# A change to a kernel

A Trainium2 kernel in raw Bass. Each change is traced through the code before it is run; then its result is given, and at the end why.

## The inputs

From the reference program:

~~~python
kernel_name = 'mk_adj_preln_d2_adj_256_de66d6'
_drawn_inputs = setup_inputs
def setup_inputs(seed: int = 0):
    np.random.seed(seed)
    _w = jnp.asarray
    def _rec_inputs():
        import jax
        import jax.numpy as jnp
        _gk = jax.random.key(seed)
        x = -0.0005146 + 1 * jax.random.normal(jax.random.fold_in(_gk, 1), (8, 2048, 256), jnp.float32)
        _w = (1.0 + jnp.arange(2048, dtype=jnp.float32)) ** -0.5
        _w = _w / _w.mean()
        _pij = jnp.clip(0.015625 * _w[:, None] * _w[None, :], 0.0, 1.0)
        _a = jax.random.uniform(jax.random.fold_in(_gk, 2), (8, 2048, 2048)) < _pij
        adj = _a.astype(jnp.int32)
        return x, adj
    x, adj = _rec_inputs()
    def _L0_gnn_setup():
        import jax, jax.numpy as jnp
        import numpy as np
        B, N, C, OUT, S = (4, 2048, 256, 256, 25)
        DENSITY = 0.008
        key = jax.random.key(seed)
        kA, kX, kW = jax.random.split(key, 3)
        A = jax.random.bernoulli(kA, DENSITY, (B, N, N)).astype(jnp.int32)
        X = jax.random.normal(kX, (B, N, C), dtype=jnp.float32)
        W = jax.random.normal(kW, (2 * C, OUT), dtype=jnp.float32) * np.float32(1.0 / np.sqrt(2 * C))
        b = jnp.zeros((OUT,), dtype=jnp.float32)
        return {'A': A, 'X': X, 'W': W, 'b': b}
    _L0_gnn_all = _L0_gnn_setup()
    _L0_gnn_in = {k: v for k, v in _L0_gnn_all.items() if k in ('W', 'b', )}
    del _L0_gnn_all
    def _L1_gnn_setup():
        import jax, jax.numpy as jnp
        import numpy as np
        NEG_BIG = -9000000000000000.0
        ALPHA = 0.2
        key = jax.random.key(seed)
        k1, k2, k3, k4 = jax.random.split(key, 4)
        B, N, Fin, Fout = (8, 2048, 256, 256)
        h = jax.random.normal(k1, (B, N, Fin), dtype=jnp.float32)
        adj = jax.random.randint(k2, (B, N, N), 0, 2, dtype=jnp.int32)
        limW = 1.414 * np.sqrt(6.0 / (Fin + Fout))
        W = jax.random.uniform(k3, (Fin, Fout), jnp.float32, -limW, limW)
        lima = 1.414 * np.sqrt(6.0 / (2 * Fout + 1))
        a = jax.random.uniform(k4, (2 * Fout, 1), jnp.float32, -lima, lima)
        return {'h': h, 'adj': adj, 'W': W, 'a': a}
    _L1_gnn_all = _L1_gnn_setup()
    _L1_gnn_in = {k: v for k, v in _L1_gnn_all.items() if k in ('W', 'a', )}
    del _L1_gnn_all
    return {
        "x": x,
        "adj": adj,
        "L0_gnn_W": _L0_gnn_in["W"],
        "L0_gnn_b": _L0_gnn_in["b"],
        "L1_gnn_W": _L1_gnn_in["W"],
        "L1_gnn_a": _L1_gnn_in["a"],
    }
def setup_inputs(seed=0):
    import zlib
    import numpy as np
    out = dict(_drawn_inputs(seed))
    spreads = {'L0_gnn_b': (0.0, 0.1)}
    factors = {}
    for name, (base, spread) in spreads.items():
        noise = np.random.default_rng([zlib.crc32(name.encode()), seed]).standard_normal(out[name].shape)
        drawn = base * np.exp(spread * noise) if base else spread * noise
        out[name] = jnp.asarray(drawn.astype(out[name].dtype))
    for name, factor in factors.items():
        out[name] = (out[name] * factor).astype(out[name].dtype)
    return out
~~~

## The kernel

This version passes the check below. Parts that the changes do not touch are left out, as marked.

~~~python
from contextlib import ExitStack
import concourse.bass as bass
from concourse import mybir
P = 128
GRAPHS, NODES, CH = 8, 2048, 256
PICKS = 25
TILES_PER_GRAPH = NODES // P
TILES = GRAPHS * TILES_PER_GRAPH
TABLE_ROWS = NODES + 1
TABLE_GRAPHS = 3
ZERO_RUN = (TABLE_GRAPHS - 1) * TABLE_ROWS * CH // P
ROUNDS = (PICKS + 7) // 8
GROUP = 8
GROUPS = NODES // GROUP
TOP = 8 * ROUNDS
NORM_LEAD, UPDATE_LAG, ATTEND_LAG, MULTIPLY_LAG, RESULT_LAG = 18, 2, 18, 19, 20
LN_EPS = 1e-5
NEWTON_STEPS = 3
ROOT_PARTS = 2 + 3 * NEWTON_STEPS
NORM_PARTS = ROOT_PARTS + 3
KEY_PARTS = 5 + 2 * ROUNDS
ROOT_GUESS = 0x5F3759DF
LEAKY_SLOPE = 0.2
NEG_BIG = -9e15
CHUNKS = NODES // 512
PHASES = [
    (0, 2, "np", "np"),
    (2, 4, "npu", "npu"),
    (4, 18, "npu", "npu"),
    (18, 20, "npuca", "npucam"),
    (20, 22, "npucamr", "npucamr"),
    (22, 110, "npucamr", "npucamr"),
    (110, 128, "pucamr", "pucamr"),
    (128, 130, "ucamr", "ucamr"),
    (130, 132, "camr", "amr"),
    (132, 146, "amr", "amr"),
    (146, 148, "mr", "r"),
]
def run_steps(eng, body):
    for first, end, even, odd in PHASES:
        if end - first == 2:
            body(first, 0, even)
            body(first + 1, 1, odd)
            continue
        with eng.Fori(0, (end - first) // 2) as pair:
            body(pair * 2 + first, 0, even)
            body(pair * 2 + (first + 1), 1, odd)
def wait(eng, sem, count):
    if not isinstance(count, int) or count > 0:
        eng.wait_ge(sem, count)
def hold(eng, sem, count):
    eng.wait_ge(sem, count)
    eng.nop(nofuse=True)
def in_slot(tile, slot):
    return (tile - slot) // 2 + 1
def graph_layers(nc, x, adj, w0, b0, w1, a1, out):
    fp32, bf16 = mybir.dt.float32, mybir.dt.bfloat16
    i32, u32 = mybir.dt.int32, mybir.dt.uint32
    ALU = mybir.AluOpType
    ACT = mybir.ActivationFunctionType
    AX = mybir.AxisListType
    x_rows = x.rearrange("g n c -> (g n) c")
    adj_rows = adj.rearrange("g n m -> (g n) m")
    out_rows = out.rearrange("g n c -> (g n) c")
    table = nc.dram_tensor("table", [TABLE_GRAPHS * TABLE_ROWS, CH], fp32, kind="Internal").ap()
    x1_rows = nc.dram_tensor("x1_rows", [GRAPHS * NODES, CH], fp32, kind="Internal").ap()
    def tile_rows(rows, tile):
        return rows[bass.ds(tile * P, P), :]
    def table_tile(tile):
        graph_slot = tile // TILES_PER_GRAPH % TABLE_GRAPHS
        return table[bass.ds(graph_slot * TABLE_ROWS + tile % TILES_PER_GRAPH * P, P), :]
    with ExitStack() as ctx:
        def sb(name, shape, dt=fp32):
            return ctx.enter_context(nc.sbuf_tensor(name, shape, dt))
        def ps(name, shape, dt=fp32):
            return ctx.enter_context(nc.psum_tensor(name, shape, dt))
        def sem(name):
            return ctx.enter_context(nc.semaphore(name))
        def sem2(name):
            return [sem(f"{name}{i}") for i in range(2)]
        ident = sb("ident", [P, P])
        ident_b = sb("ident_b", [P, P], bf16)
        ones = sb("ones", [P, P])
        byte_w = sb("byte_w", [P, P // GROUP], bf16)
        group_base = sb("group_base", [P, GROUPS])
# ... lines 86 to 90 left out
        w1s = sb("w1s", [P, 2, CH + 1])
        wa = sb("wa", [P, 4])
        w2_bc = sb("w2_bc", [P, 2, P])
        ln_stats = sb("ln_stats", [P, NORM_LEAD, 6])
# ... lines 95 to 102 left out
        x_norm = sb("x_norm", [P, 2, CH])
        h_out = sb("h_out", [P, 2, CH])
        adj_pick = sb("adj_pick", [P, NODES], i32)
        is_nbr = sb("is_nbr", [P, NODES], bf16)
        is_nbr_t = sb("is_nbr_t", [P, TILES_PER_GRAPH, P], bf16)
        group_val = sb("group_val", [P, 2, GROUPS])
        top_val = sb("top_val", [P, TOP])
# ... lines 110 to 116 left out
        rows = sb("rows", [P, 2, PICKS * CH])
        x_upd = sb("x_upd", [P, 2, CH])
        h_upd = sb("h_upd", [P, 2, CH])
        agg = sb("agg", [P, CH])
        ha_t = sb("ha_t", [P, 4, P])
        x1 = sb("x1", [P, 2, CH])
        h2 = sb("h2", [P, CH])
        h2_t = sb("h2_t", [P, 2, P])
        wh = sb("wh", [P, 2 * TILES_PER_GRAPH, CH + 1])
        s1 = sb("s1", [P, 2 * TILES_PER_GRAPH])
        s2 = sb("s2", [P, 2 * NODES])
        adj_att = sb("adj_att", [P, NODES], i32)
        off_mask = sb("off_mask", [P, NODES], bf16)
# ... lines 130 to 138 left out
        zeros = wh[:].rearrange("p t c -> p (t c)")[:, 0:ZERO_RUN]
        first_x = rows[:, 0, 0:NORM_LEAD * CH].rearrange("p (t c) -> p t c", c=CH)
        first_h = rows[:, 1, 0:NORM_LEAD * CH].rearrange("p (t c) -> p t c", c=CH)
        a_bc, a_prod = e[:, 0, 0:2 * CH], e[:, 0, 2 * CH:3 * CH]
        ident_zero = e[:, 1, 0:P]
        group_base_i = adj_pick[:, 0:GROUPS]
        table_base_i = adj_pick[:, GROUPS:GROUPS + 9]
        update_ps = ps("update_ps", [P, 512])
        y_ps, wh_ps, s2_ps = update_ps[:, 0:CH], update_ps[:, 0:CH + 1], update_ps[:, CH + 128:CH + 256]
        nbr_ps = [ps(f"nbr_ps{i}", [P, 8, P], bf16) for i in range(2)]
        byte_ps = ps("byte_ps", [P, 512])
        pt_ps = [ps(f"pt_ps{i}", [P, 4, P]) for i in range(2)]
        att_ps = ps("att_ps", [P, 512])
        weights_loaded, x_first_loaded = sem("weights_loaded"), [sem(f"x_first_loaded{i}") for i in range(3)]
        pool_made, dve_consts_made, wa_made = sem("pool_made"), sem("dve_consts_made"), sem("wa_made")
        ident_made, first_shift_made = sem("ident_made"), sem("first_shift_made")
        zeros_made, zero_stored = sem("zeros_made"), sem("zero_stored")
        x_norm_loaded, adj_pick_loaded, x_upd_loaded = sem2("x_norm_loaded"), sem("adj_pick_loaded"), sem2("x_upd_loaded")
        h_upd_loaded, adj_att_loaded, x1_att_loaded = sem2("h_upd_loaded"), sem("adj_att_loaded"), sem2("x1_att_loaded")
        rows_loaded = sem2("rows_loaded")
        h_stored, x1_stored, result_stored = sem2("h_stored"), sem2("x1_stored"), sem2("result_stored")
        dve_done = sem("dve_done")
        ln_shift_made, h_made = sem("ln_shift_made"), sem("h_made")
        nbr_made, nbr_ps_made, nbr_t_made, byte_made = sem("nbr_made"), sem("nbr_ps_made"), sem("nbr_t_made"), sem("byte_made")
        vals_made, picks_made = sem("vals_made"), sem("picks_made")
        agg_made, ha_ps_made, ha_t_made, y_made = sem("agg_made"), sem("ha_ps_made"), sem("ha_t_made"), sem("y_made")
        x1_made, h2_made, h2_ps_made, h2_t_made = sem("x1_made"), sem("h2_made"), sem("h2_ps_made"), sem("h2_t_made")
        wh_ps_made, s2_made = sem("wh_ps_made"), sem("s2_made")
        s2_cur_made, mask_made, masked_made = sem("s2_cur_made"), sem("mask_made"), sem("masked_made")
# ... lines 168 to 172 left out
        def _(sp):
            third = NORM_LEAD // 3
            for i, loaded in enumerate(x_first_loaded):
                sp.dma_start(first_x[:, i * third:(i + 1) * third, :],
                             x_rows[i * third * P:(i + 1) * third * P, :].rearrange("(t p) c -> p t c", p=P)
                             ).then_inc(loaded, 16)
            sp.dma_start(w1s[:, :, 0:CH], w1.rearrange("(k p) o -> p k o", p=P)).then_inc(weights_loaded, 16)
            sp.dma_start(a_bc, a1.rearrange("n a -> a n").broadcast_to([P, 2 * CH])).then_inc(weights_loaded, 16)
            sp.dma_start(w0_sb[:], w0.rearrange("(k p) o -> p k o", p=P)).then_inc(weights_loaded, 16)
            sp.dma_start(b0_sb[:], b0.rearrange("(a n) -> a n", a=1)).then_inc(weights_loaded, 16)
            sp.wait_ge(zeros_made, 1)
            sp.dma_start(table[NODES:TABLE_ROWS, :], zeros[0:1, 0:CH]).then_inc(zero_stored, 16)
            others = table[TABLE_ROWS:TABLE_GRAPHS * TABLE_ROWS, :].rearrange("r c -> (r c)")
            sp.dma_start(others.rearrange("(p f) -> p f", p=P), zeros).then_inc(zero_stored, 16)
            def step(k, slot, stages):
                nrm, upd, att = k + NORM_LEAD, k - UPDATE_LAG, k - ATTEND_LAG
                if "p" in stages:
                    if isinstance(k, int) and k == 0:
                        sp.wait_ge(dve_consts_made, 2)
                    wait(sp, nbr_made, k)
                    sp.dma_start(adj_pick[:], tile_rows(adj_rows, k)).then_inc(adj_pick_loaded, 16)
                if "a" in stages:
                    wait(sp, mask_made, att)
                    sp.dma_start(adj_att[:], tile_rows(adj_rows, att)).then_inc(adj_att_loaded, 16)
                if "u" in stages:
                    wait(sp, x1_made, upd - 1)
                    sp.dma_start(x_upd[:, slot, :], tile_rows(x_rows, upd)).then_inc(x_upd_loaded[slot], 16)
                    wait(sp, ha_ps_made, upd - 1)
                    wait(sp, h_stored[slot], in_slot(upd, slot) * 16)
                    sp.dma_start(h_upd[:, slot, :], table_tile(upd)).then_inc(h_upd_loaded[slot], 16)
                if "a" in stages:
                    wait(sp, result_made, att - 1)
                    wait(sp, x1_stored[slot], in_slot(att, slot) * 16)
                    sp.dma_start(x1_att[:, slot, :], tile_rows(x1_rows, att)).then_inc(x1_att_loaded[slot], 16)
                if "n" in stages:
                    wait(sp, h_made, nrm - 1)
                    sp.dma_start(x_norm[:, slot, :], tile_rows(x_rows, nrm)).then_inc(x_norm_loaded[slot], 16)
            run_steps(sp, step)
            for stored in (*h_stored, *x1_stored, *result_stored):
                sp.wait_ge(stored, TILES // 2 * 16)
            sp.wait_ge(zero_stored, 32)
        @block.gpsimd
        def _(pool):
            pool.memset(ident_zero, 0.0).then_inc(pool_made, 1)
            pool.memset(ones[:], 1.0).then_inc(pool_made, 1)
            pool.memset(byte_w[:], 0.0).then_inc(pool_made, 1)
            pool.iota(group_base_i, [[-GROUPS, GROUPS]], base=GROUPS * GROUPS, channel_multiplier=0).then_inc(pool_made, 1)
            pool.iota(table_base_i, [[0, 3], [TABLE_ROWS, TABLE_GRAPHS]], base=NODES,
                      channel_multiplier=0).then_inc(pool_made, 1)
            pool.iota(group_off[:], [[0, TOP], [1, GROUP]], base=0, channel_multiplier=0).then_inc(pool_made, 1)
            for o in range(GROUP):
                pool.memset(group_bits[:, :, o:o + 1], 1 << (GROUP - 1 - o)).then_inc(pool_made, 1)
            pool.wait_ge(pool_made, 14)
            pool.affine_select(out=ident[:], in_=ident_zero, compare_op=ALU.not_equal, fill=1.0, base=0,
                               pattern=[[-1, P]], channel_multiplier=1).then_inc(pool_made, 1)
            for o in range(GROUP):
                pool.affine_select(out=byte_w[:], in_=byte_w[:], compare_op=ALU.not_equal,
                                   fill=float(1 << (GROUP - 1 - o)), base=-o,
                                   pattern=[[-GROUP, P // GROUP]], channel_multiplier=1).then_inc(pool_made, 1)
                pool.wait_ge(pool_made, 16 + o)
            pool.wait_ge(zero_stored, 32)
            def step(k, slot, stages):
                if "p" in stages:
                    graph = k // TILES_PER_GRAPH
                    for stored in h_stored:
                        pool.wait_ge(stored, (graph + 1) * (TILES_PER_GRAPH // 2 * 16))
                    if isinstance(k, int) and k == 1:
                        for stored in h_stored:
                            pool.wait_ge(stored, NORM_LEAD // 2 * 16)
                    wait(pool, agg_made, k - 1)
                    hold(pool, picks_made, k + 1)
                    for i in range(PICKS):
                        pool.indirect_dma_start(
                            out=rows[:, slot, i * CH:(i + 1) * CH], out_offset=None, in_=table,
                            in_offset=bass.IndirectOffsetOnAxis(ap=picks[:, slot, i:i + 1], axis=0),
                        ).then_inc(rows_loaded[slot], 16)
            run_steps(pool, step)
        @block.vector
        def _(dve):
            dones = [0]
            def done(instruction):
                instruction.then_inc(dve_done, 1)
                dones[0] += 1
                return dones[0]
            def after(count):
                dve.wait_ge(dve_done, count)
            def restart():
                after(dones[0])
                dve.sem_clear(dve_done)
                dones[0] = 0
            def norm_root(part, scale, columns):
                var, root, err = ln_var[:, columns], ln_root[:, columns], ln_err[:, columns]
                if part == 0:
# ... lines 266 to 272 left out
                    return dve.scalar_tensor_tensor(err, err, -0.5, var, ALU.mult, ALU.mult)
                return dve.scalar_tensor_tensor(scale if part == ROOT_PARTS - 1 else root, err, 1.5, root,
                                                ALU.add, ALU.mult)
            dve.memset(zeros, 0.0).then_inc(zeros_made, 1)
            for tile in range(NORM_LEAD):
                if tile % (NORM_LEAD // 3) == 0:
                    dve.wait_ge(x_first_loaded[tile // (NORM_LEAD // 3)], 16)
                last = dve.bn_stats(ln_stats[:, tile, :], first_x[:, tile, :])
            after(done(last))
# ... lines 282 to 286 left out
            dve.scalar_tensor_tensor(first_shift[:], ln_mv[:, :, 0], -1.0, first_scale[:], ALU.mult,
                                     ALU.mult).then_inc(first_shift_made, 1)
            dve.wait_ge(pool_made, 23)
            dve.tensor_copy(group_base[:], group_base_i).then_inc(dve_consts_made, 1)
            dve.tensor_copy(table_base[:], table_base_i).then_inc(dve_consts_made, 1)
            dve.tensor_copy(ident_b[:], ident[:]).then_inc(dve_consts_made, 1)
            dve.wait_ge(weights_loaded, 64)
            for half in range(2):
                for k in range(2):
                    n = 2 * half + k
                    after(done(dve.tensor_tensor(a_prod, w1s[:, k, 0:CH], a_bc[:, half * CH:(half + 1) * CH], ALU.mult)))
                    after(done(dve.tensor_reduce(out=wa[:, n:n + 1], in_=a_prod, axis=AX.X, op=ALU.add)))
            for k in range(2):
                dve.tensor_copy(w1s[:, k, CH:CH + 1], wa[:, k:k + 1]).then_inc(dve_consts_made, 1)
                dve.tensor_scalar(w2_bc[:, k, :], ones[:], wa[:, 2 + k:3 + k], None,
                                  ALU.mult).then_inc(dve_consts_made, 1)
            dve.wait_ge(zero_stored, 32)
            dve.memset(wh[:, :, CH:CH + 1], 1.0).then_inc(dve_consts_made, 1)
            dve.wait_ge(dve_consts_made, 8)
            restart()
            def step(k, slot, stages):
                nrm, upd, att, res = k + NORM_LEAD, k - UPDATE_LAG, k - ATTEND_LAG, k - RESULT_LAG
                if "p" in stages:
                    wait(dve, nbr_ps_made, k * 2)
                    dve.wait_ge(adj_pick_loaded, (k + 1) * 16)
                    dve.tensor_scalar(is_nbr[:], adj_pick[:], 0, None, ALU.not_equal).then_inc(nbr_made, 1)
                if "r" in stages:
                    dve.wait_ge(att_made, res + 1)
                    inv = done(dve.reciprocal(inv_sum[:], att_ps[:, CH:CH + 1]))
                if "a" in stages:
                    dve.wait_ge(adj_att_loaded, (att + 1) * 16)
                    dve.tensor_scalar(off_mask[:], adj_att[:], 0, NEG_BIG, ALU.is_le,
                                      ALU.mult).then_inc(mask_made, 1)
                if "r" in stages:
                    dve.wait_ge(x1_att_loaded[slot], in_slot(res, slot) * 16)
                    wait(dve, result_stored[slot], (in_slot(res, slot) - 1) * 16)
                    after(inv)
                    dve.scalar_tensor_tensor(result[:, slot, :], att_ps[:, 0:CH], inv_sum[:], x1_att[:, slot, :],
                                             ALU.mult, ALU.add).then_inc(result_made, 1)
                def maximum(part):
                    quarter = slice(part * CH // 4, (part + 1) * CH // 4)
                    return dve.tensor_reduce(
                        out=agg[:, quarter], in_=rows[:, slot, :].rearrange("p (k c) -> p c k", c=CH)[:, quarter, :],
                        axis=AX.X, op=ALU.max)
                if "u" in stages:
                    dve.wait_ge(rows_loaded[slot], in_slot(upd, slot) * (PICKS * 16))
                    wait(dve, ha_ps_made, upd)
                    maximum(0)
                    maximum(1)
                if "p" in stages:
                    dve.wait_ge(byte_made, k + 1)
                    based = done(dve.scalar_tensor_tensor(group_val[:, 1, :], byte_ps[:, 0:GROUPS], 0.0, group_base[:],
                                                          ALU.is_gt, ALU.mult))
                if "u" in stages:
                    maximum(2)
                if "p" in stages:
                    after(based)
                    dve.tensor_tensor(group_val[:, 0, :], group_val[:, 1, :], byte_ps[:, 0:GROUPS],
                                      ALU.add).then_inc(vals_made, 1)
                if "u" in stages:
                    maximum(3).then_inc(agg_made, 1)
                if "a" in stages:
                    dve.wait_ge(mask_made, att + 1)
                    wait(dve, pt_ps_made, (att - 1) * CHUNKS)
                    if "c" in stages:
                        dve.wait_ge(s2_cur_made, att + 1)
                    dve.nop(nofuse=True)
                    dve.tensor_tensor_reduce(out=e[:, slot, :], in0=s2_cur[:], in1=off_mask[:], scale=1.0,
                                             scalar=-3.0e38, op0=ALU.add, op1=ALU.max,
                                             accum_out=row_max[:]).then_inc(masked_made, 1)
                if "p" in stages:
                    hold(dve, vals_made, k + 1)
                    for n in range(ROUNDS):
                        eight = top_val[:, 8 * n:8 * n + 8]
                        now, then = group_val[:, n % 2, :], group_val[:, 1 - n % 2, :]
                        grouped = done(dve.max(eight, now))
                        if n < ROUNDS - 1:
                            after(grouped)
                            after(done(dve.match_replace(then, eight, now, 0.0)))
                if "a" in stages:
                    dve.wait_ge(masked_made, att + 1)
                    pre = done(dve.tensor_scalar(neg_pre[:], row_max[:], s1[:, bass.ds(att % (2 * TILES_PER_GRAPH), 1)],
                                                 -1.0, ALU.add, ALU.mult))
                    dve.wait_ge(pre_made, att + 1)
                    dve.scalar_tensor_tensor(e[:, slot, :], e[:, slot, :], LEAKY_SLOPE, e[:, slot, :], ALU.mult, ALU.max)
                    wait(dve, prob_made, att - 1)
                    after(pre)
                    dve.scalar_tensor_tensor(neg_max[:, slot:slot + 1], neg_pre[:], LEAKY_SLOPE, neg_pre[:], ALU.mult,
                                             ALU.min).then_inc(neg_max_made, 1)
                if "n" in stages:
                    dve.wait_ge(x_norm_loaded[slot], in_slot(nrm - NORM_LEAD, slot) * 16)
                    stats = done(dve.bn_stats(ln_stats[:, 0, :], x_norm[:, slot, :]))
                    wait(dve, h_made, nrm - 1)
                if "u" in stages:
                    dve.wait_ge(y_made, upd + 1)
                    dve.wait_ge(x_upd_loaded[slot], in_slot(upd, slot) * 16)
                    wait(dve, x1_stored[slot], (in_slot(upd, slot) - 1) * 16)
                    dve.scalar_tensor_tensor(x1[:, slot, :], y_ps, 0.0, x_upd[:, slot, :], ALU.max,
                                             ALU.add).then_inc(x1_made, 1)
                    wait(dve, h2_made, upd - 1)
                c = slice(0 if "n" in stages else 1, 2 if "u" in stages else 1)
                last_norm = last_key = 0
                def norm_part(part):
                    if part == 0:
                        if "u" not in stages:
                            return stats
                        dve.wait_ge(x1_made, upd + 1)
                        return done(dve.bn_stats(ln_stats[:, 1, :], x1[:, slot, :]))
                    after(last_norm)
                    if part == 1:
                        if "n" in stages:
                            last = dve.bn_aggr(ln_mv[:, 0, :], ln_stats[:, 0, :])
                        if "u" in stages:
                            last = dve.bn_aggr(ln_mv[:, 1, :], ln_stats[:, 1, :])
                        return done(last)
                    if part < NORM_PARTS - 1:
                        return done(norm_root(part - 2, ln_scale[:, slot, c], c))
                    dve.scalar_tensor_tensor(ln_shift[:, slot, c], ln_mv[:, c, 0], -1.0, ln_scale[:, slot, c],
                                             ALU.mult, ALU.mult).then_inc(ln_shift_made, 1)
                def key_part(part):
                    wide = [P, TOP, GROUP]
                    after(last_key)
                    if part == 0:
                        return done(dve.tensor_copy(top_int[:], top_val[:]))
                    if part == 1:
                        return done(dve.tensor_scalar(top_col[:], top_int[:], 8, 3, ALU.logical_shift_right,
                                                      ALU.logical_shift_left))
                    if part == 2:
                        return done(dve.tensor_tensor(nbr_bits[:], top_int[:].unsqueeze(2).broadcast_to(wide),
                                                      group_bits[:], ALU.bitwise_and))
                    if part == 3:
                        return done(dve.tensor_tensor(col_keys[:], top_col[:].unsqueeze(2).broadcast_to(wide),
                                                      group_off[:], ALU.subtract))
                    if part == 4:
                        return done(dve.scalar_tensor_tensor(
                            keys[:, 0, :], nbr_bits[:].rearrange("p t o -> p (t o)"), 0,
                            col_keys[:].rearrange("p t o -> p (t o)"), ALU.not_equal, ALU.mult))
                    if part < KEY_PARTS - 1:
                        n = (part - 5) // 2
                        eight, now, then = top_keys[:, 8 * n:8 * n + 8], keys[:, n % 2, :], keys[:, 1 - n % 2, :]
                        if part % 2 == 1:
                            return done(dve.max(eight, now))
                        return done(dve.match_replace(then, eight, now, 0.0))
                    dve.tensor_scalar(picks[:, slot, :], top_keys[:, 0:PICKS], -1.0,
                                      table_base[:, bass.ds(k // TILES_PER_GRAPH, 1)], ALU.mult,
                                      ALU.add).then_inc(picks_made, 1)
                if "p" in stages:
                    last_key = grouped
                for part in range(max(NORM_PARTS, KEY_PARTS)):
                    if part < KEY_PARTS and "p" in stages:
                        last_key = key_part(part)
                    if part < NORM_PARTS and ("n" in stages or "u" in stages):
                        last_norm = norm_part(part)
                restart()
            run_steps(dve, step)
        @block.scalar
        def _(act):
            act.wait_ge(first_shift_made, 1)
            for tile in range(NORM_LEAD):
                act.activation(first_h[:, tile, :], first_x[:, tile, :], ACT.Relu, bias=first_shift[:, tile:tile + 1],
                               scale=first_scale[:, tile:tile + 1]).then_inc(h_made, 1)
                if tile == TILES_PER_GRAPH:
                    act.wait_ge(zero_stored, 32)
                    for stored in h_stored:
                        act.wait_ge(stored, TILES_PER_GRAPH // 2 * 16)
                act.wait_ge(h_made, tile + 1)
                act.dma_start(table_tile(tile), first_h[:, tile, :]).then_inc(h_stored[tile % 2], 16)
            def step(k, slot, stages):
                nrm, upd, att = k + NORM_LEAD, k - UPDATE_LAG, k - ATTEND_LAG
                mul, res = k - MULTIPLY_LAG, k - RESULT_LAG
                if "p" in stages:
                    for half in range(2):
                        act.wait_ge(nbr_ps_made, k * 2 + half + 1)
                        if half == 0:
                            wait(act, byte_made, k)
                        act.activation(is_nbr_t[:, 8 * half:8 * half + 8, :], nbr_ps[half][:],
                                       ACT.Copy).then_inc(nbr_t_made, 1)
                if "c" in stages:
                    graph = att // TILES_PER_GRAPH
                    act.wait_ge(s2_made, (graph + 1) * TILES_PER_GRAPH)
                    wait(act, masked_made, att)
                    act.activation(s2_cur[:], s2[:, bass.ds(graph % 2 * NODES, NODES)],
                                   ACT.Copy).then_inc(s2_cur_made, 1)
                def copy_chunk(q):
                    act.wait_ge(pt_ps_made, mul * CHUNKS + q + 1)
                    if q == 0:
                        wait(act, att_made, mul)
                    act.activation(prob_t[:, q, :, :], pt_ps[q % 2][:], ACT.Copy).then_inc(pt_made, 1)
                def add_s1():
                    act.wait_ge(masked_made, att + 1)
                    act.activation(e[:, slot, :], e[:, slot, :], ACT.Identity,
                                   bias=s1[:, bass.ds(att % (2 * TILES_PER_GRAPH), 1)]).then_inc(pre_made, 1)
# ... lines 479 to 508 left out
                if "n" in stages:
                    act.wait_ge(ln_shift_made, k + 1)
                    wait(act, h_stored[slot], (in_slot(nrm, slot) - 1) * 16)
                    act.activation(h_out[:, slot, :], x_norm[:, slot, :], ACT.Relu, bias=ln_shift[:, slot, 0:1],
                                   scale=ln_scale[:, slot, 0:1]).then_inc(h_made, 1)
                    act.wait_ge(h_made, nrm + 1)
                    act.dma_start(table_tile(nrm), h_out[:, slot, :]).then_inc(h_stored[slot], 16)
                if "u" in stages:
                    place = upd % (2 * TILES_PER_GRAPH)
                    act.wait_ge(wh_ps_made, upd + 1)
                    act.activation(wh[:, bass.ds(place, 1), 0:CH], wh_ps[:, 0:CH], ACT.Copy)
                    act.activation(s1[:, bass.ds(place, 1)], wh_ps[:, CH:CH + 1], ACT.Copy)
                    act.activation(s2[:, bass.ds(place * P, P)], s2_ps, ACT.Copy).then_inc(s2_made, 1)
            run_steps(act, step)
        @block.tensor
        def _(pe):
            pe.wait_ge(pool_made, 23)
            pe.wait_ge(weights_loaded, 64)
            pe.wait_ge(dve_consts_made, 8)
            def step(k, slot, stages):
                upd, mul = k - UPDATE_LAG, k - MULTIPLY_LAG
                if "p" in stages:
                    pe.wait_ge(nbr_made, k + 1)
                    for half in range(2):
                        wait(pe, nbr_t_made, (k - 1) * 2 + half + 1)
                        for j in range(8):
                            col = (8 * half + j) * P
                            last = pe.transpose(nbr_ps[half][:, j, :], is_nbr[:, col:col + P], ident_b[:])
                        last.then_inc(nbr_ps_made, 1)
                    wait(pe, vals_made, k)
                    pe.wait_ge(nbr_t_made, k * 2 + 2)
                    width = P // GROUP
                    for j in range(TILES_PER_GRAPH):
                        last = pe.matmul(byte_ps[:, j * width:(j + 1) * width], is_nbr_t[:, j, :], byte_w[:],
                                         start=True, stop=True)
                    last.then_inc(byte_made, 1)
                def transpose_chunk(q):
                    wait(pe, pt_made, mul * CHUNKS + q - 1)
                    for j in range(4):
                        col = (4 * q + j) * P
                        last = pe.transpose(pt_ps[q % 2][:, j, :], e[:, 1 - slot, col:col + P], ident[:])
                    last.then_inc(pt_ps_made, 1)
                def multiply_chunk(q):
                    pe.wait_ge(pt_made, mul * CHUNKS + q + 1)
                    for j in range(4):
                        node_tile = 4 * q + j
                        place = mul // TILES_PER_GRAPH % 2 * TILES_PER_GRAPH + node_tile
                        last = pe.matmul(att_ps[:, 0:CH + 1], prob_t[:, q, j, :], wh[:, bass.ds(place, 1), :],
                                         start=node_tile == 0, stop=node_tile == TILES_PER_GRAPH - 1)
                    if q == CHUNKS - 1:
                        last.then_inc(att_made, 1)
                if "m" in stages:
                    pe.wait_ge(prob_made, mul + 1)
                    transpose_chunk(0)
                    wait(pe, result_made, mul)
                    for q in range(1, CHUNKS - 1):
                        transpose_chunk(q)
                        multiply_chunk(q - 1)
                if "u" in stages:
                    wait(pe, s2_made, upd)
                    pe.wait_ge(h_upd_loaded[slot], in_slot(upd, slot) * 16)
                    pe.wait_ge(agg_made, upd + 1)
                    for j in range(4):
                        half = (h_upd[:, slot, :] if j < 2 else agg[:])[:, j % 2 * P:(j % 2 + 1) * P]
                        last = pe.transpose(update_ps[:, j * P:(j + 1) * P], half, ident[:])
                    last.then_inc(ha_ps_made, 1)
                    pe.wait_ge(ha_t_made, upd + 1)
                    for j in range(4):
                        pe.matmul(y_ps, ha_t[:, j, :], w0_sb[:, j, :], start=j == 0, stop=False)
                    pe.matmul(y_ps, ones[0:1, :], b0_sb[:], start=False, stop=True).then_inc(y_made, 1)
                if "m" in stages:
                    transpose_chunk(CHUNKS - 1)
                    multiply_chunk(CHUNKS - 2)
                    multiply_chunk(CHUNKS - 1)
                if "u" in stages:
                    pe.wait_ge(h2_made, upd + 1)
                    for j in range(2):
                        last = pe.transpose(update_ps[:, j * P:(j + 1) * P], h2[:, j * P:(j + 1) * P], ident[:])
                    last.then_inc(h2_ps_made, 1)
                    pe.wait_ge(h2_t_made, upd + 1)
                    for j in range(2):
                        pe.matmul(wh_ps, h2_t[:, j, :], w1s[:, j, :], start=j == 0, stop=j == 1)
# ... lines 591 to 594 left out
_INS = ["x", "adj", "L0_gnn_W", "L0_gnn_b", "L1_gnn_W", "L1_gnn_a"]
def kernel(**inputs):
# ... lines 597 to 601 left out
    for name in _INS:
        array = np.ascontiguousarray(inputs[name])
        arrays[name] = array
        args.append(nc.dram_tensor(name, array.shape, mybir.dt.from_np(array.dtype), kind="ExternalInput").ap())
    out = nc.dram_tensor("out", (GRAPHS, NODES, CH), mybir.dt.float32, kind="ExternalOutput").ap()
# ... lines 607 to 610 left out
~~~

## The check

Each version is built for the chip and then run in the instruction-level simulator with its race detector on. The run must end, and the outputs must be finite and agree with the reference within bounds. A version can fail by a data race, a semaphore race, a deadlock, NaN or inf, wrong values, a read of memory that it has not written, or a refusal by the build. The simulator fills memory that was never written with NaN and refuses most reads of bytes that still belong to an earlier tile. The race detector takes semaphore waits and drains, with what follows from them, as order. Queue order serves between TensorE's matmuls and transposes, except in the row-tile case below; on another engine it does not order a compute instruction's write after an earlier compute instruction's read, whatever the distance. It also counts as data races, when nothing orders them, two engines on one PSUM bank and 32-partition quadrant, reads included; two matmuls from different row tiles of one tiling mode into one bank and quadrant; and two Pool instructions in which different Q7 cores both read or both write the same 16 partitions, the cores being counted from each operand's start partition. A wait on an engine's compute instruction covers its earlier compute instructions. Most reads of SBUF or PSUM bytes last written under another tensor's name are refused, padding included.

## Change 1, to the kernel above

~~~diff
--- before.py
+++ after.py
@@ -13,7 +13,7 @@
 GROUP = 8
 GROUPS = NODES // GROUP
 TOP = 8 * ROUNDS
-NORM_LEAD, UPDATE_LAG, ATTEND_LAG, MULTIPLY_LAG, RESULT_LAG = 18, 2, 18, 19, 20
+NORM_LEAD, UPDATE_LAG, MASK_LAG, ATTEND_LAG, MULTIPLY_LAG, RESULT_LAG = 18, 2, 17, 18, 19, 20
 LN_EPS = 1e-5
 NEWTON_STEPS = 3
 ROOT_PARTS = 2 + 3 * NEWTON_STEPS
@@ -26,14 +26,16 @@
 PHASES = [
     (0, 2, "np", "np"),
     (2, 4, "npu", "npu"),
-    (4, 18, "npu", "npu"),
-    (18, 20, "npuca", "npucam"),
-    (20, 22, "npucamr", "npucamr"),
-    (22, 110, "npucamr", "npucamr"),
-    (110, 128, "pucamr", "pucamr"),
-    (128, 130, "ucamr", "ucamr"),
-    (130, 132, "camr", "amr"),
-    (132, 146, "amr", "amr"),
+    (4, 16, "npu", "npu"),
+    (16, 18, "npu", "npuo"),
+    (18, 20, "npuoca", "npuocam"),
+    (20, 22, "npuocamr", "npuocamr"),
+    (22, 110, "npuocamr", "npuocamr"),
+    (110, 128, "puocamr", "puocamr"),
+    (128, 130, "uocamr", "uocamr"),
+    (130, 132, "ocamr", "oamr"),
+    (132, 144, "oamr", "oamr"),
+    (144, 146, "oamr", "amr"),
     (146, 148, "mr", "r"),
 ]
 def run_steps(eng, body):
@@ -141,8 +143,8 @@
         first_h = rows[:, 1, 0:NORM_LEAD * CH].rearrange("p (t c) -> p t c", c=CH)
         a_bc, a_prod = e[:, 0, 0:2 * CH], e[:, 0, 2 * CH:3 * CH]
         ident_zero = e[:, 1, 0:P]
-        group_base_i = adj_pick[:, 0:GROUPS]
-        table_base_i = adj_pick[:, GROUPS:GROUPS + 9]
+        group_base_i = adj_att[:, 0:GROUPS]
+        table_base_i = adj_att[:, GROUPS:GROUPS + 9]
         update_ps = ps("update_ps", [P, 512])
         y_ps, wh_ps, s2_ps = update_ps[:, 0:CH], update_ps[:, 0:CH + 1], update_ps[:, CH + 128:CH + 256]
         nbr_ps = [ps(f"nbr_ps{i}", [P, 8, P], bf16) for i in range(2)]
@@ -184,16 +186,24 @@
             sp.dma_start(table[NODES:TABLE_ROWS, :], zeros[0:1, 0:CH]).then_inc(zero_stored, 16)
             others = table[TABLE_ROWS:TABLE_GRAPHS * TABLE_ROWS, :].rearrange("r c -> (r c)")
             sp.dma_start(others.rearrange("(p f) -> p f", p=P), zeros).then_inc(zero_stored, 16)
+            def store_first():
+                for tile in range(NORM_LEAD):
+                    if tile == TILES_PER_GRAPH:
+                        sp.wait_ge(zero_stored, 32)
+                        for stored in h_stored:
+                            sp.wait_ge(stored, TILES_PER_GRAPH // 2 * 16)
+                    sp.wait_ge(h_made, tile + 1)
+                    sp.dma_start(table_tile(tile), first_h[:, tile, :]).then_inc(h_stored[tile % 2], 16)
             def step(k, slot, stages):
-                nrm, upd, att = k + NORM_LEAD, k - UPDATE_LAG, k - ATTEND_LAG
-                if "p" in stages:
-                    if isinstance(k, int) and k == 0:
-                        sp.wait_ge(dve_consts_made, 2)
+                nrm, upd, mask, att = k + NORM_LEAD, k - UPDATE_LAG, k - MASK_LAG, k - ATTEND_LAG
+                if "p" in stages:
                     wait(sp, nbr_made, k)
                     sp.dma_start(adj_pick[:], tile_rows(adj_rows, k)).then_inc(adj_pick_loaded, 16)
-                if "a" in stages:
-                    wait(sp, mask_made, att)
-                    sp.dma_start(adj_att[:], tile_rows(adj_rows, att)).then_inc(adj_att_loaded, 16)
+                    if isinstance(k, int) and k == 0:
+                        store_first()
+                if "o" in stages:
+                    wait(sp, mask_made, mask)
+                    sp.dma_start(adj_att[:], tile_rows(adj_rows, mask)).then_inc(adj_att_loaded, 16)
                 if "u" in stages:
                     wait(sp, x1_made, upd - 1)
                     sp.dma_start(x_upd[:, slot, :], tile_rows(x_rows, upd)).then_inc(x_upd_loaded[slot], 16)
@@ -222,6 +232,7 @@
             pool.iota(group_off[:], [[0, TOP], [1, GROUP]], base=0, channel_multiplier=0).then_inc(pool_made, 1)
             for o in range(GROUP):
                 pool.memset(group_bits[:, :, o:o + 1], 1 << (GROUP - 1 - o)).then_inc(pool_made, 1)
+            pool.memset(zeros, 0.0).then_inc(zeros_made, 1)
             pool.wait_ge(pool_made, 14)
             pool.affine_select(out=ident[:], in_=ident_zero, compare_op=ALU.not_equal, fill=1.0, base=0,
                                pattern=[[-1, P]], channel_multiplier=1).then_inc(pool_made, 1)
@@ -273,7 +284,6 @@
                     return dve.scalar_tensor_tensor(err, err, -0.5, var, ALU.mult, ALU.mult)
                 return dve.scalar_tensor_tensor(scale if part == ROOT_PARTS - 1 else root, err, 1.5, root,
                                                 ALU.add, ALU.mult)
-            dve.memset(zeros, 0.0).then_inc(zeros_made, 1)
             for tile in range(NORM_LEAD):
                 if tile % (NORM_LEAD // 3) == 0:
                     dve.wait_ge(x_first_loaded[tile // (NORM_LEAD // 3)], 16)
@@ -290,61 +300,70 @@
             dve.tensor_copy(group_base[:], group_base_i).then_inc(dve_consts_made, 1)
             dve.tensor_copy(table_base[:], table_base_i).then_inc(dve_consts_made, 1)
             dve.tensor_copy(ident_b[:], ident[:]).then_inc(dve_consts_made, 1)
-            dve.wait_ge(weights_loaded, 64)
-            for half in range(2):
+            dve.wait_ge(dve_consts_made, 3)
+            restart()
+            def weight_constants():
+                dve.wait_ge(weights_loaded, 64)
+                for half in range(2):
+                    for k in range(2):
+                        n = 2 * half + k
+                        after(done(dve.tensor_tensor(a_prod, w1s[:, k, 0:CH], a_bc[:, half * CH:(half + 1) * CH], ALU.mult)))
+                        after(done(dve.tensor_reduce(out=wa[:, n:n + 1], in_=a_prod, axis=AX.X, op=ALU.add)))
                 for k in range(2):
-                    n = 2 * half + k
-                    after(done(dve.tensor_tensor(a_prod, w1s[:, k, 0:CH], a_bc[:, half * CH:(half + 1) * CH], ALU.mult)))
-                    after(done(dve.tensor_reduce(out=wa[:, n:n + 1], in_=a_prod, axis=AX.X, op=ALU.add)))
-            for k in range(2):
-                dve.tensor_copy(w1s[:, k, CH:CH + 1], wa[:, k:k + 1]).then_inc(dve_consts_made, 1)
-                dve.tensor_scalar(w2_bc[:, k, :], ones[:], wa[:, 2 + k:3 + k], None,
-                                  ALU.mult).then_inc(dve_consts_made, 1)
-            dve.wait_ge(zero_stored, 32)
-            dve.memset(wh[:, :, CH:CH + 1], 1.0).then_inc(dve_consts_made, 1)
-            dve.wait_ge(dve_consts_made, 8)
-            restart()
+                    dve.tensor_copy(w1s[:, k, CH:CH + 1], wa[:, k:k + 1]).then_inc(dve_consts_made, 1)
+                    dve.tensor_scalar(w2_bc[:, k, :], ones[:], wa[:, 2 + k:3 + k], None,
+                                      ALU.mult).then_inc(dve_consts_made, 1)
+                dve.wait_ge(zero_stored, 32)
+                dve.memset(wh[:, :, CH:CH + 1], 1.0).then_inc(dve_consts_made, 1)
+                dve.wait_ge(dve_consts_made, 8)
             def step(k, slot, stages):
-                nrm, upd, att, res = k + NORM_LEAD, k - UPDATE_LAG, k - ATTEND_LAG, k - RESULT_LAG
+                nrm, upd, mask = k + NORM_LEAD, k - UPDATE_LAG, k - MASK_LAG
+                att, res = k - ATTEND_LAG, k - RESULT_LAG
                 if "p" in stages:
                     wait(dve, nbr_ps_made, k * 2)
                     dve.wait_ge(adj_pick_loaded, (k + 1) * 16)
                     dve.tensor_scalar(is_nbr[:], adj_pick[:], 0, None, ALU.not_equal).then_inc(nbr_made, 1)
+                if isinstance(k, int) and k == 0:
+                    weight_constants()
+                def maximum(part):
+                    quarter = slice(part * CH // 4, (part + 1) * CH // 4)
+                    return dve.tensor_reduce(
+                        out=agg[:, quarter], in_=rows[:, slot, :].rearrange("p (k c) -> p c k", c=CH)[:, quarter, :],
+                        axis=AX.X, op=ALU.max)
+                def group_round(part):
+                    n = part // 2
+                    eight, now, then = top_val[:, 8 * n:8 * n + 8], group_val[:, n % 2, :], group_val[:, 1 - n % 2, :]
+                    if part % 2 == 0:
+                        return done(dve.max(eight, now))
+                    return done(dve.match_replace(then, eight, now, 0.0))
+                def make_mask():
+                    dve.wait_ge(adj_att_loaded, (mask + 1) * 16)
+                    wait(dve, masked_made, mask)
+                    dve.tensor_scalar(off_mask[:], adj_att[:], 0, NEG_BIG, ALU.is_le,
+                                      ALU.mult).then_inc(mask_made, 1)
+                if "u" in stages:
+                    dve.wait_ge(rows_loaded[slot], in_slot(upd, slot) * (PICKS * 16))
+                    wait(dve, ha_ps_made, upd)
+                    for part in range(3):
+                        maximum(part)
+                    maximum(3).then_inc(agg_made, 1)
                 if "r" in stages:
                     dve.wait_ge(att_made, res + 1)
                     inv = done(dve.reciprocal(inv_sum[:], att_ps[:, CH:CH + 1]))
-                if "a" in stages:
-                    dve.wait_ge(adj_att_loaded, (att + 1) * 16)
-                    dve.tensor_scalar(off_mask[:], adj_att[:], 0, NEG_BIG, ALU.is_le,
-                                      ALU.mult).then_inc(mask_made, 1)
+                if "p" in stages:
+                    dve.wait_ge(byte_made, k + 1)
+                    based = done(dve.scalar_tensor_tensor(group_val[:, 1, :], byte_ps[:, 0:GROUPS], 0.0, group_base[:],
+                                                          ALU.is_gt, ALU.mult))
                 if "r" in stages:
                     dve.wait_ge(x1_att_loaded[slot], in_slot(res, slot) * 16)
                     wait(dve, result_stored[slot], (in_slot(res, slot) - 1) * 16)
                     after(inv)
                     dve.scalar_tensor_tensor(result[:, slot, :], att_ps[:, 0:CH], inv_sum[:], x1_att[:, slot, :],
                                              ALU.mult, ALU.add).then_inc(result_made, 1)
-                def maximum(part):
-                    quarter = slice(part * CH // 4, (part + 1) * CH // 4)
-                    return dve.tensor_reduce(
-                        out=agg[:, quarter], in_=rows[:, slot, :].rearrange("p (k c) -> p c k", c=CH)[:, quarter, :],
-                        axis=AX.X, op=ALU.max)
-                if "u" in stages:
-                    dve.wait_ge(rows_loaded[slot], in_slot(upd, slot) * (PICKS * 16))
-                    wait(dve, ha_ps_made, upd)
-                    maximum(0)
-                    maximum(1)
-                if "p" in stages:
-                    dve.wait_ge(byte_made, k + 1)
-                    based = done(dve.scalar_tensor_tensor(group_val[:, 1, :], byte_ps[:, 0:GROUPS], 0.0, group_base[:],
-                                                          ALU.is_gt, ALU.mult))
-                if "u" in stages:
-                    maximum(2)
                 if "p" in stages:
                     after(based)
                     dve.tensor_tensor(group_val[:, 0, :], group_val[:, 1, :], byte_ps[:, 0:GROUPS],
                                       ALU.add).then_inc(vals_made, 1)
-                if "u" in stages:
-                    maximum(3).then_inc(agg_made, 1)
                 if "a" in stages:
                     dve.wait_ge(mask_made, att + 1)
                     wait(dve, pt_ps_made, (att - 1) * CHUNKS)
@@ -356,34 +375,41 @@
                                              accum_out=row_max[:]).then_inc(masked_made, 1)
                 if "p" in stages:
                     hold(dve, vals_made, k + 1)
-                    for n in range(ROUNDS):
-                        eight = top_val[:, 8 * n:8 * n + 8]
-                        now, then = group_val[:, n % 2, :], group_val[:, 1 - n % 2, :]
-                        grouped = done(dve.max(eight, now))
-                        if n < ROUNDS - 1:
-                            after(grouped)
-                            after(done(dve.match_replace(then, eight, now, 0.0)))
+                    grouped = group_round(0)
+                if "o" in stages:
+                    make_mask()
+                if "p" in stages:
+                    after(grouped)
+                    grouped = group_round(1)
                 if "a" in stages:
                     dve.wait_ge(masked_made, att + 1)
                     pre = done(dve.tensor_scalar(neg_pre[:], row_max[:], s1[:, bass.ds(att % (2 * TILES_PER_GRAPH), 1)],
                                                  -1.0, ALU.add, ALU.mult))
+                if "p" in stages:
+                    after(grouped)
+                    grouped = group_round(2)
+                if "n" in stages:
+                    dve.wait_ge(x_norm_loaded[slot], in_slot(nrm - NORM_LEAD, slot) * 16)
+                    wait(dve, h_made, nrm - 1)
+                    stats = done(dve.bn_stats(ln_stats[:, 0, :], x_norm[:, slot, :]))
+                if "p" in stages:
+                    for part in range(3, 2 * ROUNDS - 1):
+                        after(grouped)
+                        grouped = group_round(part)
+                if "u" in stages:
+                    dve.wait_ge(y_made, upd + 1)
+                    dve.wait_ge(x_upd_loaded[slot], in_slot(upd, slot) * 16)
+                    wait(dve, x1_stored[slot], (in_slot(upd, slot) - 1) * 16)
+                    dve.scalar_tensor_tensor(x1[:, slot, :], y_ps, 0.0, x_upd[:, slot, :], ALU.max,
+                                             ALU.add).then_inc(x1_made, 1)
+                    wait(dve, h2_made, upd - 1)
+                def leaky():
                     dve.wait_ge(pre_made, att + 1)
                     dve.scalar_tensor_tensor(e[:, slot, :], e[:, slot, :], LEAKY_SLOPE, e[:, slot, :], ALU.mult, ALU.max)
                     wait(dve, prob_made, att - 1)
                     after(pre)
                     dve.scalar_tensor_tensor(neg_max[:, slot:slot + 1], neg_pre[:], LEAKY_SLOPE, neg_pre[:], ALU.mult,
                                              ALU.min).then_inc(neg_max_made, 1)
-                if "n" in stages:
-                    dve.wait_ge(x_norm_loaded[slot], in_slot(nrm - NORM_LEAD, slot) * 16)
-                    stats = done(dve.bn_stats(ln_stats[:, 0, :], x_norm[:, slot, :]))
-                    wait(dve, h_made, nrm - 1)
-                if "u" in stages:
-                    dve.wait_ge(y_made, upd + 1)
-                    dve.wait_ge(x_upd_loaded[slot], in_slot(upd, slot) * 16)
-                    wait(dve, x1_stored[slot], (in_slot(upd, slot) - 1) * 16)
-                    dve.scalar_tensor_tensor(x1[:, slot, :], y_ps, 0.0, x_upd[:, slot, :], ALU.max,
-                                             ALU.add).then_inc(x1_made, 1)
-                    wait(dve, h2_made, upd - 1)
                 c = slice(0 if "n" in stages else 1, 2 if "u" in stages else 1)
                 last_norm = last_key = 0
                 def norm_part(part):
@@ -437,6 +463,8 @@
                         last_key = key_part(part)
                     if part < NORM_PARTS and ("n" in stages or "u" in stages):
                         last_norm = norm_part(part)
+                    if part == 0 and "a" in stages:
+                        leaky()
                 restart()
             run_steps(dve, step)
         @block.scalar
@@ -445,12 +473,6 @@
             for tile in range(NORM_LEAD):
                 act.activation(first_h[:, tile, :], first_x[:, tile, :], ACT.Relu, bias=first_shift[:, tile:tile + 1],
                                scale=first_scale[:, tile:tile + 1]).then_inc(h_made, 1)
-                if tile == TILES_PER_GRAPH:
-                    act.wait_ge(zero_stored, 32)
-                    for stored in h_stored:
-                        act.wait_ge(stored, TILES_PER_GRAPH // 2 * 16)
-                act.wait_ge(h_made, tile + 1)
-                act.dma_start(table_tile(tile), first_h[:, tile, :]).then_inc(h_stored[tile % 2], 16)
             def step(k, slot, stages):
                 nrm, upd, att = k + NORM_LEAD, k - UPDATE_LAG, k - ATTEND_LAG
                 mul, res = k - MULTIPLY_LAG, k - RESULT_LAG
@@ -523,10 +545,12 @@
         @block.tensor
         def _(pe):
             pe.wait_ge(pool_made, 23)
-            pe.wait_ge(weights_loaded, 64)
-            pe.wait_ge(dve_consts_made, 8)
+            pe.wait_ge(dve_consts_made, 3)
             def step(k, slot, stages):
                 upd, mul = k - UPDATE_LAG, k - MULTIPLY_LAG
+                if isinstance(k, int) and k == UPDATE_LAG:
+                    pe.wait_ge(weights_loaded, 64)
+                    pe.wait_ge(dve_consts_made, 8)
                 if "p" in stages:
                     pe.wait_ge(nbr_made, k + 1)
                     for half in range(2):
@@ -560,10 +584,10 @@
                 if "m" in stages:
                     pe.wait_ge(prob_made, mul + 1)
                     transpose_chunk(0)
+                    transpose_chunk(1)
+                    transpose_chunk(2)
                     wait(pe, result_made, mul)
-                    for q in range(1, CHUNKS - 1):
-                        transpose_chunk(q)
-                        multiply_chunk(q - 1)
+                    multiply_chunk(0)
                 if "u" in stages:
                     wait(pe, s2_made, upd)
                     pe.wait_ge(h_upd_loaded[slot], in_slot(upd, slot) * 16)
@@ -572,14 +596,17 @@
                         half = (h_upd[:, slot, :] if j < 2 else agg[:])[:, j % 2 * P:(j % 2 + 1) * P]
                         last = pe.transpose(update_ps[:, j * P:(j + 1) * P], half, ident[:])
                     last.then_inc(ha_ps_made, 1)
+                if "m" in stages:
+                    transpose_chunk(3)
+                    multiply_chunk(1)
+                if "u" in stages:
                     pe.wait_ge(ha_t_made, upd + 1)
                     for j in range(4):
                         pe.matmul(y_ps, ha_t[:, j, :], w0_sb[:, j, :], start=j == 0, stop=False)
                     pe.matmul(y_ps, ones[0:1, :], b0_sb[:], start=False, stop=True).then_inc(y_made, 1)
                 if "m" in stages:
-                    transpose_chunk(CHUNKS - 1)
-                    multiply_chunk(CHUNKS - 2)
-                    multiply_chunk(CHUNKS - 1)
+                    multiply_chunk(2)
+                    multiply_chunk(3)
                 if "u" in stages:
                     pe.wait_ge(h2_made, upd + 1)
                     for j in range(2):
~~~

### Trace

1. Hunks in order.
- Constants: adds MASK_LAG 17.
- PHASES: a new letter "o"; 4-18 is split at 16, 132-146 at 144.
- `group_base_i`, `table_base_i` move from `adj_pick` to `adj_att`.
- SP: the 18 first h stores (`first_h`, `h_stored`) move here; the wait `dve_consts_made` 2 goes; adj_att loads go one step earlier.
- Pool: memset of `zeros` (in `wh`), `zeros_made`; DVE loses it.
- DVE setup: weight constants move into step 0, after `is_nbr`.
- DVE step: all four maxima come first, the result later, mask for tile k-17, group rounds interleaved, `leaky` inside the norm/key loop.
- ACT: the first-store block goes.
- PE: waits 64 and 8 move to k==2; chunks are reordered over `pt_ps`, `att_ps`, `update_ps`.

2. Stage ranges. "o" first appears at k=17 (odd string of 16-18), mask=0, and last at k=144, mask=127: 128 masks. "a" stays 18..145, "m" 19..146, "r" 20..147, "c" through 130. With "c" and "p" unchanged, every count keeps its base.

3. Does the first adj_att load overwrite the iota bytes before DVE copies them? At k=17 SP has passed `wait(sp, nbr_made, k)` with 17. DVE's increments follow `dve.wait_ge(dve_consts_made, 3)`, which covers both copies. The copies follow `pool_made` 23, which covers the iotas. Both names are `adj_att`, int32. `adj_pick` has no earlier user now, so its dropped wait guarded nothing else.

4. zeros. ZERO_RUN = 2*2049*256/128 = 8196 of 32*257 = 8224 floats. Pool writes and increments `zeros_made`; SP waits 1; both DMAs end in `zero_stored` 32, which DVE awaits before `memset(wh[:, :, CH:CH + 1])`. ACT's first write to `wh` (k=2) follows `wh_ps_made`, and PE waited `dve_consts_made` 8 at the top of k==2. Ordered.

5. Setup order. `dve_consts_made` goes 3, then +4, +1 = 8, all on DVE. `restart()` clears `dve_done` after its own count, and step 0 counts afresh. `first_shift` reads `ln_mv`; step 0 rewrites `ln_mv`. The wait on 3 covers that earlier instruction. `a_prod` is guarded by `after(done(...))`. PE before k=2 uses only `ident_b` and `byte_w`, covered by 3 and 23. The k==2 test sees a Python int, since phases 0-2 and 2-4 are unrolled.

6. First stores. SP at k=0 issues the adj_pick load, then per tile waits `h_made` tile+1. At tile 16 it waits `zero_stored` 32 and both `h_stored` 128, so a Pool wait on 128 cannot be met by tiles 16 or 17. ACT at k=0 waits `h_stored[0]` (10-1)*16 = 144 before issuing tile 18, likewise slot 1, and this also carries `zero_stored` through SP. SP's `h_upd` wait of 16 at k=2 comes after its own 128. No partial-count problem.
Can SP block DVE? ACT's loop needs only `first_shift_made`; DVE posts it before step 0. No cycle.

7. Could Pool's gather at k=0 into `rows[:, 0]` hit ACT's read of `first_x` tile 17? `picks_made` 1 follows `byte_made` 1, which follows `nbr_t_made` 2, an ACT instruction after the whole loop; it covers the earlier ones. At k=1 Pool waits 144 on both before writing over `first_h`.

8. Mask. Middle trip k=50: mask=33, att=32. SP waits `mask_made` 33 (adj_att tiles 0..32 have been read), loads tile 33. DVE runs TTR for 32, then `make_mask` waits `masked_made` 33, then overwrites `off_mask`. The TTR at k=51 waits `mask_made` 34. At k=17 the masked wait is 0 and off_mask has no reader. Closed.

9. Group rounds. Parts 0,1,2 and 3..6 give max, replace, ... max: four maxes, three replaces, as before. Each is preceded by `after(grouped)`; part 0 by `hold(dve, vals_made, k + 1)`. The last `grouped` seeds `last_key`. `based` writes `group_val[:, 1]` after the previous `restart()`.

10. Result move. DVE at k waits `byte_made` k+1 before the result; PE posts it in its "p" block before `wait(pe, result_made, mul)`. SP's `result_made` k-19 is met by DVE's step k result, which needs the x1_att load of step k-2; the x_norm wait comes later on DVE. No cycle. `inv_sum` WAR: later waits on `vals_made` or `masked_made` cover the reader; for 146 to 147, `att_made` 128 follows PE's wait `result_made` 127.

11. PE chunks. t2 waits `pt_made` 4*mul+1 (chunk 0 copied from `pt_ps[0]`), t3 waits 4*mul+2. multiply 0 alone starts `att_ps` and comes after the result wait. Multiplies stay 0,1,2,3. `update_ps` is not written between the ha transposes and `ha_t_made`; t3 and m1 use other banks. Old code needed copies 0 and 1 before `ha_ps_made`; new code still needs copy 0 before it, through t2 and m0, and copy 1 before the `ha_t_made` wait, through t3 and m1. An ACT order that served the old code therefore serves this one: copy 1 had to precede ha_t, copy 2 has its transpose even earlier, and copy 3's comes earlier.

12. `leaky` now follows the x1 write and `norm_part(0)`. Is there a cycle? x1 needs `y_made`, hence ACT's ha_t copy; `neg_max_made` is needed by ACT's exponential. If ACT awaited `neg_max_made` before its ha_t copy, this would hang. That order lies in the omitted lines 479-508, so it is not decided here. `add_s1` needs only `masked_made`, earlier on DVE. ACT's h2 work waits `ln_shift_made`, which follows `leaky`, so that side is safe in either order.

13. `leaky` hazards. Its e access waits `pre_made`; neg_max waits `prob_made` att-1 and `after(pre)`. The next `neg_pre` write, even at k>=130 where no `done` follows `leaky`, comes after `masked_made` for a TTR issued after `leaky`; that wait covers it. `leaky` runs for "oamr" and "amr" too, since its test stands outside the norm and key tests. `c` and `last_norm` are unaffected. `ln_scale` writes still come after the `h_made` and `h2_made` waits; `ln_stats[:, 0]` was last read before `restart()`.

14. Legality. Pool's memset target is SBUF, fp32, start partition 0. No new PSUM operand goes to Pool, and no tensor grows.

15. No fault appears in the printed lines. The riskiest new access is the adj_att load over the iota constants, closed by `wait(sp, nbr_made, k)` after `dve.wait_ge(dve_consts_made, 3)`. The residual risk is a deadlock from the unseen ACT order in step 12. The forecast is a pass.

Verdict before the run: it passes the check (chance of passing: 85 in 100).

### Result

The version passed the check.

## Why change 1 passed

A near version failed with a data race:

~~~text
RaceCondition: Single-core race (core 0)
WRITE(off_mask) without proper synchronization with prior op READ(off_mask) which is DVE instruction #851, but this WRITE is only synchronized with DVE instructions through #850.
Prior Instruction I-2974 : DVE TENSOR_TENSOR_REDUCE_ADD_MAX out=[dt.float32@e_set:[[4096, 128], [1, 2048]], dt.float32@row_max_set:[[1, 128], [1, 1]]] in=[dt.float32@s2_cur_set:[[2048, 128], [1, 2048]], dt.bfloat16@off_mask_set:[[2048, 128], [1, 2048]], -300000000000000000000000000000000000000, 1] isa_opcode=174 verify=True op_name=TENSOR_TENSOR_REDUCE_ADD_MAX rd1_en=True subdim=0 shape=CustomDveShape.TTSS imm2=0.0 row=1 perf_max=0 stateful=False 
[cut]
~~~

From that version to this one:

~~~diff
--- before.py
+++ after.py
@@ -339,4 +339,5 @@
                 def make_mask():
                     dve.wait_ge(adj_att_loaded, (mask + 1) * 16)
+                    wait(dve, masked_made, mask)
                     dve.tensor_scalar(off_mask[:], adj_att[:], 0, NEG_BIG, ALU.is_le,
                                       ALU.mult).then_inc(mask_made, 1)
~~~

The place that could most easily have broken is the single-buffered `off_mask`. The change makes the mask for tile k-17 in the same step in which `tensor_tensor_reduce` reads the mask for tile k-18.

At k=50 the reduction reads mask 32 and raises `masked_made` to 33. `make_mask` then overwrites `off_mask` for tile 33. Its line `wait(dve, masked_made, mask)`, with mask=33, is met only when that read has completed.

The near version lacks exactly this line. Its message names READ(off_mask) by DVE instruction #851, a TENSOR_TENSOR_REDUCE_ADD_MAX, against a WRITE synchronized only through #850. The writer is likely the `tensor_scalar` in `make_mask`. The cover through #850 likely comes from `hold(dve, vals_made, k + 1)`, whose producer is issued just before the reduction.

The deciding rule comes from the check's text: on an engine other than TensorE, queue order does not order a compute instruction's write after an earlier compute instruction's read. The message confirms it. The `adj_att_loaded` wait cannot help, since its DMA follows only the previous mask.

In the kernel before the change, mask and reduction belonged to the same tile. The mask write there stood after the previous step's `restart()`. The previous step's `dve.wait_ge(masked_made, att + 1)`, passed on the Vector engine after its reduction, already covered that read. How the chip would treat the missing wait is not run.

The trace in hindsight. The forecast was right. Step 8 decided it: with mask=33 and att=32 at k=50, `masked_made` 33 is the count that the reduction of that step posts. It did quote the right wait, and the near run confirms that it is needed. Yet step 15 named the `adj_att` load over the iota constants as the riskiest access, not this one. Step 12 rested on the left-out ACT lines, both for the order of the exponential and for the claim about h2 work; the pass settles that no deadlock arises there in the simulator. Step 11 leaned on the unseen ACT order as well, and the pass settles it likewise.

To carry over. When a producer is moved one tile ahead of its reader over a single buffer on the Vector engine, check for a wait in that same step that covers the reader, for example on its own completion count or on a later Vector compute instruction's, or for an explicit drain, since the check does not take queue order there for a compute instruction's write after an earlier compute instruction's read.
